# A change to a kernel

A Trainium2 kernel in raw Bass. Each change is traced through the code before it is run; then its result is given, and at the end why.

## The kernel

This version passes the check below. Parts that the changes do not touch are left out, as marked.

~~~python
from contextlib import ExitStack
import numpy as np
import concourse.bass as bass
from concourse import mybir
# ... lines 5 to 10 stand in the diff
P = 128
T = 2048
DM = 128
C = 512
NCH = T // C
TILES = C // P
HEADS, DH, WIN = 8, 64, 64
HP = HEADS // 2
# ... lines 19 to 21 left out
NS = 64
L = 64
NL = T // L
# ... lines 25 to 30 stand in the diff
SS_SHIFT = 20
LOG_EXP_SET = 6
def shape_constants():
    f = np.float32
# ... lines 35 to 52 left out
    ident = np.eye(P)
    centre = ident - 1.0 / DM
    mean = np.full((P, P), 1.0 / DM)
    heads = (i[:, None] // DH == i[None, :] // DH) * 1.0
    flip = ((i[:, None] < L) & (i[:, None] + i[None, :] == L - 1)) * 1.0
    taps = np.tile(L - 1.0 - np.arange(L)[None, :], (P, 1))
# ... lines 59 to 73 stand in the diff
OUTPUT = PAIR_OUT + HEADS - 1
DRAIN = OUTPUT - HEADS + 1
def macaron_kernel(nc, ins, out, stages="FSFMUM"):
    with ExitStack() as ctx:
        arena = ctx.enter_context(nc.sbuf_tensor("arena", [P, 53200], F32))
        top = [0]
        def cols(n):
            a = arena[:, top[0]:top[0] + n]
            top[0] += n
            return a
        def sem(name):
            return ctx.enter_context(nc.semaphore(name))
        X = cols(T)
        YA, YB = cols(T + 4), cols(T + 4)
# ... lines 88 to 94 stand in the diff
        SSMP = cols(SSM_COLS + 2 * DM)
        work = top[0]
        ident, centre, mean, heads_sum, flip = [CST[:, k * P:(k + 1) * P] for k in range(5)]
        o = 5 * P
# ... lines 99 to 104 stand in the diff
        w1 = WM[:, 0:2 * HID]
        w2 = WM[:, 2 * HID:2 * HID + 3 * DM].rearrange("p (k n) -> p k n", k=3)
# ... lines 107 to 126 left out
        top[0] = work + 9 * C
# ... lines 128 to 132 left out
        top[0] = work + C
        A64 = cols(DM * NL).rearrange("p (d c) -> p d c", c=NL)
        top[0] = work + 9 * C
        E = cols(DM * NS)
        UH = cols(DM * NL).rearrange("p (d c) -> p d c", c=NL)
        SS = cols(DM * NL).rearrange("p (d c) -> p d c", c=NL)
        SSO = SS.rearrange("p d c -> p (d c)")[:, 0:T]
        assert top[0] <= 53200
# ... lines 141 to 161 stand in the diff
            "wa_in", "wm_in", "hc_in", "v_carry", "v_shift", "moe_w_in", "moe_s_in", "unit_in", "x_out")]
        table_dve, table_act, kt_prod, kt_weighed, kt_sum, kt_exp, kt_done, gt_prod, gt_exp, gt_done = [sem(n) for n in (
            "table_dve", "table_act", "kt_prod", "kt_weighed", "kt_sum", "kt_exp", "kt_done", "gt_prod", "gt_exp", "gt_done")]
        mask_done, pool_init, x_ffn, x_ssm, x_unit = [sem(n) for n in (
            "mask_done", "pool_init", "x_ffn", "x_ssm", "x_unit")]
        e_exp, e_prod, e_done, u_mm, u_evac, state_mm, state_evac, state_scan = [sem(n) for n in (
# ... lines 168 to 175 stand in the diff
            "cen", "sq", "var", "log", "rstd", "mid", "out")]
        mlp_out, yb_ready = sem("mlp_out"), sem("yb_ready")
        copied, swap_in = sem("copied"), (sem("swap_q_in"), sem("swap_k_in"))
        proj, rotated, rot_sum, halo, no_keys, sq_done, ss_mm, ss_log, ss_rstd, unit_done = [sem(n) for n in (
            "proj", "rotated", "rot_sum", "halo", "no_keys", "sq_done", "ss_mm", "ss_log", "ss_rstd", "unit_done")]
        v_mm, v_evac, s_mm, s_max, s_sub, p_exp, pt_mm, pt_evac, o_mm, o_rec, o_norm = [sem(n) for n in (
# ... lines 182 to 189 stand in the diff
            for s in mine:
                eng.sem_inc(s, CREDIT)
        plan, norms, seen = [], 0, {"F": 0, "S": 0, "M": 0, "U": 0}
        for kind in stages:
# ... lines 194 to 199 stand in the diff
                return
            kind, _, run = plan[k - 1]
            if kind == "F":
                eng.wait_ge(x_ffn, run + 1)
# ... lines 204 to 210 stand in the diff
            count = 2 * NCH * call
            def run(steps, new, old, after=lambda t: None):
                for t in steps:
                    def at(k):
                        chunk = new if t >= k else old
# ... lines 216 to 221 left out
            run(range(DRAIN), None, ((NCH - 1) * C, d * NCH + (count + NCH - 1)), draining)
# ... lines 223 to 226 left out
        def _(sp):
            sp.dma_start(CST, ins["cst"]).then_inc(cst_in, 16)
            sp.dma_start(X, ins["x"]).then_inc(x_in, 16)
            sp.dma_start(WA, ins["wa"][0]).then_inc(wa_in, 16)
            sp.dma_start(ON.rearrange("p t n -> p (t n)"), ins["mask"]).then_inc(mask_in, 16)
# ... lines 232 to 237 stand in the diff
            for k, (kind, norm0, run) in enumerate(plan):
                if kind == "F":
                    call = run
                    sp.wait_ge(pool_init, 3 * (call + 1))
                    need(sp, ln_out, norm0 + NCH)
                    def step(t, at):
                        if at(0):
# ... lines 245 to 250 left out
                            for block in range(4):
                                to, frm = block * 32, (block ^ 1) * 32
# ... lines 253 to 259 left out
                if kind == "S":
# ... lines 261 to 263 left out
                    sp.dma_start(kernel_dram.ap(), KC).then_inc(kernel_out, 16)
                    sp.wait_ge(kernel_out, 16)
                    sp.dma_start(TG[0:L], bass.AP(kernel_dram.ap().tensor, 0, [[1, L], [2 * L - 1, DM], [1, L]])).then_inc(toeplitz_in, 16)
                    if "M" in stages:
                        sp.wait_ge(x_ssm, NCH)
                        load_experts()
                if kind == "M":
                    if run == 0 and "S" not in stages:
                        load_experts()
                    x_whole(sp, k)
# ... lines 274 to 279 stand in the diff
            x_whole(sp, len(plan))
            sp.dma_start(out, X).then_inc(x_out, 16)
            sp.wait_ge(x_out, 16)
        @block.tensor
# ... lines 284 to 290 stand in the diff
                need(pe, ln_sq, n0 + (c + 1))
                mm(bank[4 + c][:], mean, sq[:, c % 2], start=True, stop=True).then_inc(ln_var, 1)
# ... lines 293 to 317 left out
            def attention(call, d, n1):
# ... lines 319 to 387 left out
                def step(t, at):
# ... lines 389 to 406 left out
            def mlp(call, d, n1):
                def hidden(j, c, g):
                    k0, m = HBLK[j]
                    need(pe, hm_done, g * 3 + (j - 2))
                    for half in range(2):
                        last = mm(bank[2 * j + half][0:m, :], w1[:, half * HID + k0:half * HID + k0 + m],
                                  H2[:, bass.ds(c, C)], start=True, stop=True)
                    last.then_inc(ag_mm, 1)
# ... lines 415 to 419 left out
                g0 = d * NCH + 2 * NCH * call
# ... lines 421 to 431 left out
            def ssm(norm0):
# ... lines 433 to 462 left out
                for q in range(NCH):
                    for k in range(8):
                        last = mm(bank[4 + q][:, k * L:(k + 1) * L], YS[0:L, 8 * q + k, :], flip[0:L, 0:L], start=True, stop=True)
                    last.then_inc(yt_mm, 1)
                for q in range(NCH):
# ... lines 468 to 511 stand in the diff
                    pe.wait_ge(rms_sq, c + 1)
                    if c >= 2:
                        pe.wait_ge(rms_sqrt, c - 1)
                    mm(bank[6 + c % 2][:], mean, sq[:, c % 2], start=True, stop=True).then_inc(rms_mm, 1)
# ... lines 516 to 531 left out
            for k, (kind, norm0, run) in enumerate(plan):
# ... lines 533 to 544 left out
                elif kind == "M":
                    mixture(norm0, run)
                elif kind == "U":
                    unit(norm0)
        @block.scalar
# ... lines 550 to 556 stand in the diff
                    engine=mybir.EngineType.Activation))
            def norm_square(n0, c):
                need(act, ln_cen, n0 + (c + 1))
                need(act, ln_var, n0 + (c - 1))
                A(sq[:, c % 2], bank[c][:], ACT.Square).then_inc(ln_sq, 1)
            def norm_root(n0, c):
                need(act, ln_var, n0 + (c + 1))
                need(act, ln_rstd, n0 + (c - 1))
                A(lt[:, c % 2], bank[4 + c][:], ACT.Ln, bias=eps_c).then_inc(ln_log, 1)
# ... lines 566 to 586 left out
            def attention(call, d, n1):
# ... lines 588 to 618 left out
                def step(t, at):
# ... lines 620 to 653 left out
            def ssm(norm0):
# ... lines 655 to 664 left out
                for q in range(8):
                    act.wait_ge(u_mm, q + 1)
                    A(UH[0:L, :, 4 * q:4 * q + 4], bank[q % 4][0:L, :].rearrange("p (c d) -> p d c", d=DM),
                      ACT.Copy).then_inc(u_evac, 1)
                tables()
                act.wait_ge(state_mm, 8)
                for q in range(8):
                    act.wait_ge(y_mm, q + 1)
                    A(YS[0:L, :, 16 * q:16 * q + 16], bank[q % 4][0:L, :].rearrange("p (d c) -> p c d", c=NL),
                      ACT.Copy).then_inc(y_evac, 1)
                for q in range(NCH):
# ... lines 676 to 692 stand in the diff
                for c in range(NCH):
                    if c >= 2:
                        act.wait_ge(rms_mm, c - 1)
                    A(sq[:, c % 2], YB[:, c * C:(c + 1) * C], ACT.Square).then_inc(rms_sq, 1)
                for c in range(NCH):
                    act.wait_ge(rms_mm, c + 1)
                    A(H2[:, c * C:(c + 1) * C], bank[6 + c % 2][:], ACT.Sqrt, bias=zero_c).then_inc(rms_sqrt, 1)
# ... lines 700 to 707 left out
            for k, (kind, norm0, run) in enumerate(plan):
# ... lines 709 to 726 left out
                elif kind == "U":
                    unit(norm0)
                    log_exp_table()
        @block.vector
        def _(dve):
# ... lines 732 to 738 stand in the diff
            def across(v, n):
                return v.unsqueeze(1).to_broadcast([v.shape[0], n, v.shape[1]])
            def small_tables():
                dve.wait_ge(ssm_in, 16)
                TT(cb, prm_c, prm_b, ALU.mult).then_inc(table_dve, 1)
                TT(cb_t[L:P], prm_c_t[L:P], prm_b_t[L:P], ALU.mult).then_inc(table_dve, 1)
                dve.wait_ge(table_dve, 2)
                dve.wait_ge(table_act, 4)
                nc.vector.tensor_scalar(a_c, a_c, edt, -1.0, ALU.mult, ALU.mult).then_inc(table_dve, 1)
# ... lines 748 to 785 left out
            def attention(call, d, draining):
                def rotate(u, c, g):
                    k = u % 2
                    chunk = bass.ds(c, C)
# ... lines 790 to 820 left out
                def residual(c, g):
                    need(dve, wo_mm, g + 1)
                    for p0, p1, shift in halves:
                        to = bass.ds(c + shift, C)
                        last = TT(YB[p0:p1, to], bank[7][p0:p1, :], YA[p0:p1, to], ALU.add)
                    last.then_inc(yb_ready, 1)
                def step(t, at):
# ... lines 828 to 843 left out
            def mlp(call, d):
# ... lines 845 to 850 left out
                def residual(c, g):
                    need(dve, w2_mm, g * 3 + 3)
                    for p0, p1, shift in halves:
                        to = bass.ds(c + shift, C)
# ... lines 855 to 857 left out
                g0 = d * NCH + 2 * NCH * call
# ... lines 859 to 864 left out
            def ssm(norm0):
# ... lines 866 to 876 left out
                for q in range(8):
# ... lines 878 to 880 left out
                    if q % 4 == 3:
# ... lines 882 to 884 left out
                        nc.vector.tensor_tensor_scan(flat(UH), flat(A64), flat(SS), 0.0, ALU.mult, ALU.add).then_inc(state_scan, 1)
                for q in range(NCH):
                    c = slice(q * C, (q + 1) * C)
                    dve.wait_ge(wout_mm, q + 1)
                    STT(out=SSO[:, c], in0=bank[q][:], scalar=b_out, in1=YB[:, c], op0=ALU.add, op1=ALU.add).then_inc(ssm_sum, 1)
# ... lines 890 to 939 stand in the diff
                    dve.wait_ge(rms_sqrt, c + 1)
                    nc.vector.tensor_scalar(r, r, 1e-8, None, ALU.add).then_inc(rms_dve, 1)
                    dve.wait_ge(rms_dve, 2 * c + 1)
                    nc.vector.reciprocal(r, r).then_inc(rms_dve, 1)
                    dve.wait_ge(rms_dve, 2 * c + 2)
                    TT(r, YB[:, c * C:(c + 1) * C], r, ALU.mult).then_inc(xn_done, 1)
                for c in range(NCH + 1):
# ... lines 947 to 951 left out
                    if c:
                        cc, b = slice((c - 1) * C, c * C), (c - 1) % 2
# ... lines 954 to 960 left out
            for k, (kind, norm0, run) in enumerate(plan):
# ... lines 962 to 993 left out
                elif kind == "M":
                    mixture(run)
                elif kind == "U":
                    unit()
# ... lines 998 to 1007 stand in the diff
                    wide = lambda v: v.unsqueeze(2).to_broadcast([L, 32, L])
                    for q in range(4):
                        nc.gpsimd.tensor_tensor(TG[L:P, 32 * q:32 * q + 32, :], wide(a_t[L:P, 32 * q:32 * q + 32]),
                                                decays[L:P].unsqueeze(1).to_broadcast([L, 32, L]), ALU.mult).then_inc(gt_prod, 1)
                    for q in range(4):
                        pool.wait_ge(gt_exp, q + 1)
                        v = TG[L:P, 32 * q:32 * q + 32, :]
                        nc.gpsimd.tensor_tensor(v, v, wide(cb_t[L:P, 32 * q:32 * q + 32]), ALU.mult).then_inc(gt_done, 1)
# ... lines 1016 to 1023 left out
                with pool.Fori(0, 2) as d:
                    need(pool, s_mm, (d + 2 * run) * (NCH * 8))
                    zeros = zero_c.unsqueeze(2).to_broadcast([P, HP, WIN])
# ... lines 1027 to 1037 left out
def kernel(**inputs):
# ... lines 1039 to 1062 left out
    ssm = np.concatenate([la, b_, c_, col(a["L0_attn_log_dt"]), col(a["L0_attn_D_param"]), col(a["L0_attn_ln_gamma"]),
                          col(a["L0_attn_ln_beta"]), col(a["L0_attn_b_out"]),
                          by_state(la), by_state(b_), by_state(c_),
                          np.tile(a["L0_attn_log_dt"][None, :], (P, 1)), a["L0_attn_W_out"].T], 1)
# ... lines 1067 to 1086 left out
~~~

## The check

Each version is built for the chip and then run in the instruction-level simulator with its race detector on. The run must end, and the outputs must be finite and agree with the reference within bounds. A version can fail by a data race, a semaphore race, a deadlock, NaN or inf, wrong values, a read of memory that it has not written, or a refusal by the build. The simulator fills memory that was never written with NaN and refuses most reads of bytes that still belong to an earlier tile. The race detector takes semaphore waits and drains, with what follows from them, as order. Queue order serves between TensorE's matmuls and transposes, except in the row-tile case below; on another engine it does not order a compute instruction's write after an earlier compute instruction's read, whatever the distance. It also counts as data races, when nothing orders them, two engines on one PSUM bank and 32-partition quadrant, reads included; two matmuls from different row tiles of one tiling mode into one bank and quadrant; and two Pool instructions in which different Q7 cores both read or both write the same 16 partitions, the cores being counted from each operand's start partition. A wait on an engine's compute instruction covers its earlier compute instructions. Most reads of SBUF or PSUM bytes last written under another tensor's name are refused, padding included.

## Change 1, to the kernel above

~~~diff
--- before.py
+++ after.py
@@ -5,6 +5,7 @@
 F32 = mybir.dt.float32
 BF16 = mybir.dt.bfloat16
 U32 = mybir.dt.uint32
+I32 = mybir.dt.int32
 ALU = mybir.AluOpType
 ACT = mybir.ActivationFunctionType
 AX = mybir.AxisListType
@@ -25,6 +26,10 @@
 NE, MH = 8, 512
 MB = MH // P
 VW = DH + 1
+NT = 2 * T // P + NE - 1
+ROW = DM + 2
+REGION = T
+SLOTS = NE * REGION + (NT + 1) * P
 LN_EPS = 1e-5
 CREDIT = 4
 LN2 = float(np.log(2.0))
@@ -59,15 +64,21 @@
     decays = taps + 1.0
     back = -(L - 1.0 - i[:, None] % L)
     expert = np.tile(np.arange(NE)[None, :], (P, 1))
+    earlier = (i[:, None] < i[None, :]) * 1.0
+    counts = np.tile(P * np.arange(TILES * NCH)[None, :], (P, 1))
+    slots = np.tile(np.arange(NT)[None, :], (P, 1))
+    token = i[:, None] + P * np.arange(TILES * NCH)[None, :]
+    spare = 2.0 * T + i[:, None]
     cols = [ident, centre, mean, heads, flip, taps, decays, expert, back,
             np.full((P, 1), LN_EPS), np.full((P, 1), 2.0 ** (SS_SHIFT - 84)),
-            np.full((P, 1), 0.5 * SS_SHIFT * LN2), np.zeros((P, 1))]
+            np.full((P, 1), 0.5 * SS_SHIFT * LN2), np.zeros((P, 1)),
+            earlier, np.ones((P, P)), counts, slots, token, i[:, None], spare]
     return rot, mask.astype(f), np.concatenate(cols, 1).astype(f)
 NPRM_A, NPRM_M = 4, 9
 WA_COLS = 3 * INNER + HP * DM + NPRM_A
 WM_COLS = 2 * HID + 3 * DM + NPRM_M
 SSM_COLS = 3 * NS + 5 + 3 * DM + DM + DM
-ROUTER_STEPS = 13
+ROUTE_STEPS, RANK_STEPS, MAP_STEPS = 10, 8, 25
 ROTATE, SCALE, SCORES, PROBS, VALUES = 1, 2, 3, 4, 5
 PROJECT_V, FIRST_V = VALUES - 1, 2
 PAIR_OUT = VALUES + 2
@@ -88,7 +99,7 @@
         H2 = cols(T)
         ROT = cols(4 * T).rearrange("p (k t) -> p k t", k=4)
         WA, WM = cols(WA_COLS), cols(WM_COLS)
-        CST = cols(5 * P + 2 * L + NE + 5)
+        CST = cols(7 * P + 2 * L + NE + 5 + 2 * T // P + NT + 2)
         MASK = cols(T // 2).bitcast(BF16)
         IDENTB = cols(P // 2).bitcast(BF16)
         R = cols(2 * NE * MH)
@@ -99,6 +110,12 @@
         taps, decays, expert_id = CST[:, o:o + L], CST[:, o + L:o + 2 * L], CST[:, o + 2 * L:o + 2 * L + NE]
         o += 2 * L + NE
         back, eps_c, tiny_c, unshift_c, zero_c = [CST[:, o + k:o + k + 1] for k in range(5)]
+        o += 5
+        earlier, ones = CST[:, o:o + P], CST[:, o + P:o + 2 * P]
+        o += 2 * P
+        counts, slot_ids = CST[:, o:o + T // P], CST[:, o + T // P:o + T // P + NT]
+        o += T // P + NT
+        token_ids, row_id, spare_row = CST[:, o:o + T // P], CST[:, o + T // P:o + T // P + 1], CST[:, o + T // P + 1:o + T // P + 2]
         w_qkv = WA[:, 0:3 * INNER]
         w_o = WA[:, 3 * INNER:3 * INNER + HP * DM].rearrange("p (h n) -> p h n", h=HP)
         prm_a = WA[:, WA_COLS - NPRM_A:WA_COLS]
@@ -141,21 +158,39 @@
         YS = E[:, 0:DM * NL].rearrange("p (c d) -> p c d", d=DM)
         YT = E[:, DM * NL:DM * NL + T]
         top[0] = work + 9 * C
-        HB = cols(2 * MB * C).rearrange("p (b k n) -> p b k n", b=2, k=MB)
-        ACC, TMP = cols(C), cols(2 * C).rearrange("p (b n) -> p b n", b=2)
         MB1, MB2, WR = cols(NE * MB), cols(NE * DM), cols(NE)
-        PB, WTS, OH, OH2, TOPV = [cols(T // P * NE).rearrange("p (t e) -> p t e", e=NE) for _ in range(5)]
+        by_tile = lambda n: cols(T // P * n).rearrange("p (t e) -> p t e", e=n)
+        PB, MINE, PRE, TOPV, IDXF = [by_tile(NE) for _ in range(5)]
+        OH = cols(T // P * 2 * NE).rearrange("p (t k e) -> p t k e", k=2, e=NE)
         TOPI = cols(T // P * NE).bitcast(U32).rearrange("p (t e) -> p t e", e=NE)
-        IDXF = cols(T // P * NE).rearrange("p (t e) -> p t e", e=NE)
         RM, RSUM = cols(T // P), cols(T // P)
+        SLOTF = by_tile(2)
+        SLOT = cols(T // P * 2).bitcast(U32).rearrange("p (t k) -> p t k", k=2)
+        RUN, CNT, HAVE, LAST, FIRST, ROW0, FILL = [cols(NE) for _ in range(7)]
+        OVER = cols(NE * T // P).rearrange("p (e t) -> p e t", e=NE)
+        MAPA, MAPB = [cols(NT * NE).rearrange("p (s e) -> p s e", e=NE) for _ in range(2)]
+        TILE_E, TILE_ROW, TILE_FILL, VALID, SPARE = [cols(NT) for _ in range(5)]
+        TILE_EI, TILE_EO, TILE_EB, TILE_ROWI = [cols(NT).bitcast(I32) for _ in range(4)]
+        XTOK = cols(T // P * ROW).rearrange("p (t n) -> p t n", n=ROW)
+        XG = cols(4 * ROW).rearrange("p (b n) -> p b n", b=4)
+        XT = cols(2 * P).rearrange("p (b n) -> p b n", b=2)
+        W1E, HB, GT = [cols(2 * MH).rearrange("p (b n) -> p b n", b=2) for _ in range(3)]
+        YO = cols(4 * DM).rearrange("p (b n) -> p b n", b=4)
+        DST, DSTF = cols(4).bitcast(U32), cols(8)
+        shared = top[0]
+        YC = cols(2 * T).rearrange("p (k t n) -> p k t n", k=2, n=DM)
+        ACC = cols(2 * C).rearrange("p (b n) -> p b n", b=2)
+        top[0] = shared
         WU = cols(2 * 256 + 2 * DM + 7)
         UV = cols(8 * C).rearrange("p (b k n) -> p b k n", b=2, k=4)
         assert top[0] <= 53200
         TG = R.rearrange("p (d i) -> p d i", i=L)
-        MW1 = R[:, 0:NE * MH].rearrange("p (e n) -> p e n", e=NE)
-        MW2 = R[:, NE * MH:2 * NE * MH].rearrange("p (e k n) -> p e k n", e=NE, k=MB)
+        MW1, MW2 = R[:, 0:NE * MH], R[:, NE * MH:2 * NE * MH]
+        ZEROS = R[:, 0:SLOTS * ROW // P // 8]
         bank = [ctx.enter_context(nc.psum_tensor(f"bank{i}", [P, C], F32)) for i in range(8)]
         kernel_dram = nc.dram_tensor("ssm_kernel", [P, 2 * L - 1], F32, kind="Internal")
+        rows_dram = nc.dram_tensor("moe_rows", [SLOTS, ROW], F32, kind="Internal")
+        outs_dram = nc.dram_tensor("moe_outs", [2 * T + NT * P, DM], F32, kind="Internal")
         x_in, cst_in, rot_in, mask_in, ssm_in, kernel_out, toeplitz_in, e_in = [sem(n) for n in (
             "x_in", "cst_in", "rot_in", "mask_in", "ssm_in", "kernel_out", "toeplitz_in", "e_in")]
         wa_in, wm_in, hc_in, v_carry, v_shift, moe_w_in, moe_s_in, unit_in, x_out = [sem(n) for n in (
@@ -168,8 +203,11 @@
             "e_exp", "e_prod", "e_done", "u_mm", "u_evac", "state_mm", "state_evac", "state_scan")]
         y_mm, y_evac, yt_mm, yt_evac, wout_mm, ssm_sum = [sem(n) for n in (
             "y_mm", "y_evac", "yt_mm", "yt_evac", "wout_mm", "ssm_sum")]
-        router_mm, router_dve, router_exp, router_top = [sem(n) for n in (
-            "router_mm", "router_dve", "router_exp", "router_top")]
+        router_mm, route_dve, router_exp, rank_mm, rank_dve, xtok_mm, xtok_done, rows_zero, rows_cleared, rows_out = [sem(n) for n in (
+            "router_mm", "route_dve", "router_exp", "rank_mm", "rank_dve", "xtok_mm", "xtok_done", "rows_zero", "rows_cleared", "rows_out")]
+        map_dve, xt_mm, xt_done, w1_done, h_bias, dst_step, dst_done, y_done, acc_dve = [sem(n) for n in (
+            "map_dve", "xt_mm", "xt_done", "w1_done", "h_bias", "dst_step", "dst_done", "y_done", "acc_dve")]
+        rows_in, outs_out, outs_in = [[sem(f"{n}_{b}") for b in range(4)] for n in ("rows_in", "outs_out", "outs_in")]
         rms_sq, rms_mm, rms_sqrt, rms_dve, xn_done, uv_mm, uv_silu, gated, uo_mm, unit_sum = [sem(n) for n in (
             "rms_sq", "rms_mm", "rms_sqrt", "rms_dve", "xn_done", "uv_mm", "uv_silu", "gated", "uo_mm", "unit_sum")]
         ln_cen, ln_sq, ln_var, ln_log, ln_rstd, ln_mid, ln_out = [sem("ln_" + n) for n in (
@@ -182,8 +220,7 @@
             "v_mm", "v_evac", "s_mm", "s_max", "s_sub", "p_exp", "pt_mm", "pt_evac", "o_mm", "o_rec", "o_norm")]
         ot_mm, ot_evac, wo_mm = sem("ot_mm"), sem("ot_evac"), sem("wo_mm")
         ag_mm, gl_done, hm_done, w2_mm = sem("ag_mm"), sem("gl_done"), sem("hm_done"), sem("w2_mm")
-        h_mm, h_gelu, o2_mm, o2_bias, o2_weighed, o2_acc, acc_mm, x_moe = [sem(n) for n in (
-            "h_mm", "h_gelu", "o2_mm", "o2_bias", "o2_weighed", "o2_acc", "acc_mm", "x_moe")]
+        h_mm, h_gelu, o2_mm, acc_mm, x_moe = [sem(n) for n in ("h_mm", "h_gelu", "o2_mm", "acc_mm", "x_moe")]
         def need(eng, s, n):
             eng.wait_ge(s, n + CREDIT)
         def give_credit(eng, mine):
@@ -194,6 +231,8 @@
             plan.append((kind, norms, seen[kind]))
             norms += {"F": 3, "S": 2, "M": 1, "U": 1}[kind] * NCH
             seen[kind] += 1
+        def uses(b, run, t):
+            return run * len(range(b, NT, 4)) + len(range(b, t, 4))
         def x_whole(eng, k):
             if k == 0:
                 eng.wait_ge(x_in, 16)
@@ -204,7 +243,7 @@
             elif kind == "S":
                 eng.wait_ge(x_ssm, NCH)
             elif kind == "M":
-                need(eng, x_moe, NCH * (run + 1))
+                eng.wait_ge(x_moe, NCH * (run + 1))
             else:
                 eng.wait_ge(x_unit, NCH)
         def attention_steps(eng, call, d, step, draining=lambda t: None):
@@ -232,6 +271,12 @@
             sp.dma_start(SSMP[:, 0:SSM_COLS], ins["ssm"]).then_inc(ssm_in, 16)
             sp.dma_start(ROT, ins["rot"]).then_inc(rot_in, 16)
             sp.dma_start(WM, ins["wm"][0]).then_inc(wm_in, 16)
+            if "M" in stages:
+                sp.wait_ge(rows_zero, 1)
+                part = SLOTS // 8
+                for k in range(8):
+                    sp.dma_start(rows_dram.ap()[k * part:(k + 1) * part].rearrange("(p r) n -> p (r n)", p=P),
+                                 ZEROS).then_inc(rows_cleared, 16)
             def load_experts():
                 sp.dma_start(MW1, ins["mw1"]).then_inc(moe_w_in, 16)
                 sp.dma_start(MW2, ins["mw2"]).then_inc(moe_w_in, 16)
@@ -274,6 +319,21 @@
                     sp.dma_start(MB1, ins["mb1"]).then_inc(moe_s_in, 16)
                     sp.dma_start(MB2, ins["mb2"].partition_broadcast(P)).then_inc(moe_s_in, 16)
                     sp.dma_start(WR, ins["mwr"]).then_inc(moe_s_in, 16)
+                    sp.wait_ge(rows_out, 2 * T // P * 16 * (run + 1))
+                    sp.wait_ge(map_dve, MAP_STEPS * (run + 1))
+                    for t in range(NT):
+                        g = run * NT + t
+                        row = sp.value_load(TILE_ROWI[0:1, t:t + 1], min_val=0, max_val=SLOTS - P)
+                        if t >= 4:
+                            sp.wait_ge(xt_mm, g - 3)
+                            sp.wait_ge(dst_done, g - 3)
+                        sp.dma_start(XG[:, t % 4], rows_dram.ap()[bass.ds(row, P), :]).then_inc(rows_in[t % 4], 16)
+                    for b in range(4):
+                        sp.wait_ge(outs_out[b], uses(b, run, NT) * 16)
+                    for c in range(NCH):
+                        for k in range(2):
+                            of = outs_dram.ap()[k * T + c * C:k * T + (c + 1) * C].rearrange("(t p) n -> p t n", p=P)
+                            sp.dma_start(YC[:, k, c * TILES:(c + 1) * TILES], of).then_inc(outs_in[c], 16)
                 if kind == "U":
                     x_whole(sp, k)
                     sp.dma_start(WU, ins["unit"]).then_inc(unit_in, 16)
@@ -284,7 +344,7 @@
         def _(pe):
             mm = nc.tensor.matmul
             give_credit(pe, [ln_cen, ln_var, proj, ss_mm, v_mm, s_mm, pt_mm, o_mm, ot_mm, wo_mm,
-                             ag_mm, w2_mm, h_mm, o2_mm, acc_mm])
+                             ag_mm, w2_mm])
             def centred(src, c):
                 mm(bank[c][:], centre, src[:, c * C:(c + 1) * C], start=True, stop=True).then_inc(ln_cen, 1)
             def variance(n0, c):
@@ -468,44 +528,72 @@
                     pe.wait_ge(yt_evac, q + 1)
                     mm(bank[q][:], w_out, YT[:, q * C:(q + 1) * C], start=True, stop=True).then_inc(wout_mm, 1)
             def mixture(norm0, moe):
+                pe.wait_ge(moe_s_in, 48 * (moe + 1))
+                def route(c):
+                    need(pe, ln_out, norm0 + c + 1)
+                    for t in range(TILES):
+                        at = c * C + t * P
+                        last = mm(bank[4 + c][:, t * NE:(t + 1) * NE], YB[:, at:at + P], WR, start=True, stop=True)
+                    last.then_inc(router_mm, 1)
+                    for t in range(TILES):
+                        at = c * C + t * P
+                        last = nc.tensor.transpose(bank[c][:, t * P:(t + 1) * P], YB[:, at:at + P], ident)
+                    last.then_inc(xtok_mm, 1)
+                def rank(c):
+                    pe.wait_ge(route_dve, ROUTE_STEPS * (NCH * moe + c + 1))
+                    mine = MINE[:, c * TILES:(c + 1) * TILES].rearrange("p t e -> p (t e)")
+                    n = TILES * NE
+                    mm(bank[4 + c][:, n:2 * n], earlier, mine, start=True, stop=True)
+                    mm(bank[4 + c][:, 2 * n:3 * n], ones, mine, start=True, stop=True).then_inc(rank_mm, 1)
+                for c in range(NCH):
+                    route(c)
+                    if c:
+                        rank(c - 1)
+                rank(NCH - 1)
                 pe.wait_ge(moe_w_in, 32)
-                pe.wait_ge(moe_s_in, 48 * (moe + 1))
-                need(pe, ln_out, norm0 + NCH)
-                for t in range(T // P):
-                    last = mm(bank[7][:, t * NE:(t + 1) * NE], YB[:, t * P:(t + 1) * P], WR, start=True, stop=True)
-                last.then_inc(router_mm, 1)
-                def hidden(e, c, g):
+                pe.wait_ge(map_dve, MAP_STEPS * (moe + 1))
+                def take(t, g):
+                    pe.wait_ge(rows_in[t % 4], uses(t % 4, moe, t + 1) * 16)
+                    if t < 2:
+                        pe.wait_ge(xtok_done, NCH * (moe + 1))
+                    else:
+                        pe.wait_ge(xt_done, g - 1)
+                    nc.tensor.transpose(bank[t % 2][:, 0:P], XG[:, t % 4, 0:DM], ident).then_inc(xt_mm, 1)
+                def hidden(t, g):
+                    pe.wait_ge(xt_done, g + 1)
+                    pe.wait_ge(w1_done, g + 1)
+                    if t >= 2:
+                        pe.wait_ge(h_bias, g - 1)
                     for j in range(MB):
-                        need(pe, h_gelu, g * (NE * MB) + (e * MB + j - MB + 1))
-                        mm(bank[j][:], MW1[:, e, j * P:(j + 1) * P], YB[:, bass.ds(c, C)], start=True, stop=True).then_inc(h_mm, 1)
-                def expert_out(e, g):
-                    need(pe, h_gelu, g * (NE * MB) + (e + 1) * MB)
-                    need(pe, o2_bias, g * NE + (e - 1))
+                        last = mm(bank[2 + t % 2][:, j * P:(j + 1) * P], W1E[:, t % 2, j * P:(j + 1) * P], XT[:, t % 2],
+                                  start=True, stop=True)
+                    last.then_inc(h_mm, 1)
+                def expert_out(t, g):
+                    at = pe.value_load(TILE_EI[0:1, t:t + 1], min_val=0, max_val=(NE - 1) * MH)
+                    pe.wait_ge(h_gelu, g + 1)
+                    if t >= 2:
+                        pe.wait_ge(y_done, g - 1)
+                    for j in range(MB):
+                        last = mm(bank[4 + t % 2][:, 0:DM], GT[:, t % 2, j * P:(j + 1) * P], MW2[:, bass.ds(at + j * DM, DM)],
+                                  start=(j == 0), stop=(j == MB - 1))
+                    last.then_inc(o2_mm, 1)
+                g0 = NT * moe
+                take(0, g0)
+                take(1, g0 + 1)
+                for t in range(NT + 1):
+                    if t < NT:
+                        hidden(t, g0 + t)
+                    if t + 2 < NT:
+                        take(t + 2, g0 + t + 2)
+                    if t:
+                        expert_out(t - 1, g0 + t - 1)
+                for c in range(NCH):
+                    pe.wait_ge(acc_dve, 3 * (NCH * moe + c + 1))
+                    if c >= 2:
+                        pe.wait_ge(x_moe, NCH * moe + c - 1)
                     for t in range(TILES):
-                        for j in range(MB):
-                            last = mm(bank[4 + e % 2][:, t * P:(t + 1) * P], HB[:, e % 2, j, t * P:(t + 1) * P], MW2[:, e, j],
-                                      start=(j == 0), stop=(j == MB - 1))
-                    last.then_inc(o2_mm, 1)
-                def transpose_sum(g):
-                    need(pe, o2_acc, g * NE + NE)
-                    need(pe, x_moe, g)
-                    for t in range(TILES):
-                        last = nc.tensor.transpose(bank[6][:, t * P:(t + 1) * P], ACC[:, t * P:(t + 1) * P], ident)
+                        last = nc.tensor.transpose(bank[6 + c % 2][:, t * P:(t + 1) * P], ACC[:, c % 2, t * P:(t + 1) * P], ident)
                     last.then_inc(acc_mm, 1)
-                def chunk(c, g, before):
-                    for e in range(NE):
-                        hidden(e, c, g)
-                        if e > 0:
-                            if e == 1 and before is not None:
-                                transpose_sum(before)
-                            expert_out(e - 1, g)
-                        elif before is not None:
-                            expert_out(NE - 1, before)
-                chunk(0, NCH * moe, None)
-                with pe.Fori(0, NCH - 1) as i:
-                    chunk(i * C + C, i + (NCH * moe + 1), i + NCH * moe)
-                expert_out(NE - 1, NCH * moe + NCH - 1)
-                transpose_sum(NCH * moe + NCH - 1)
             def unit(norm0):
                 pe.wait_ge(unit_in, 16)
                 for c in range(NCH):
@@ -550,7 +638,7 @@
         def _(act):
             A = nc.scalar.activation
             give_credit(act, [v_carry, ln_sq, ln_log, ln_rstd, copied, sq_done, ss_log, ss_rstd, v_evac, p_exp, pt_evac,
-                              ot_evac, gl_done, h_gelu])
+                              ot_evac, gl_done])
             def log_exp_table():
                 act.add_instruction(mybir.InstLoadActFuncSet(
                     act_func_set_id=LOG_EXP_SET, name=nc.get_next_instruction_name(),
@@ -676,17 +764,31 @@
                     act.wait_ge(yt_mm, q + 1)
                     A(YT[:, q * C:(q + 1) * C], bank[4 + q][:], ACT.Copy).then_inc(yt_evac, 1)
             def mixture(moe):
-                act.wait_ge(moe_s_in, 48 * (moe + 1))
-                act.wait_ge(router_dve, ROUTER_STEPS * moe + 2)
-                A(PB, PB, ACT.Exp, bias=zero_c).then_inc(router_exp, 1)
-                with act.Fori(0, NCH) as i:
-                    g = i + NCH * moe
-                    for e in range(NE):
-                        need(act, o2_mm, g * NE + (e - 1))
-                        for j in range(MB):
-                            need(act, h_mm, g * (NE * MB) + (e * MB + j + 1))
-                            A(HB[:, e % 2, j], bank[j][:], ACT.Gelu_apprx_tanh,
-                              bias=MB1[:, e * MB + j:e * MB + j + 1]).then_inc(h_gelu, 1)
+                for c in range(NCH):
+                    k = NCH * moe + c
+                    act.wait_ge(xtok_mm, k + 1)
+                    if moe and c == 0:
+                        act.wait_ge(rows_out, 2 * T // P * 16 * moe)
+                    A(XTOK[:, c * TILES:(c + 1) * TILES, 0:DM], bank[c][:].rearrange("p (t n) -> p t n", n=DM),
+                      ACT.Copy).then_inc(xtok_done, 1)
+                    act.wait_ge(route_dve, ROUTE_STEPS * k + 2)
+                    v = PB[:, c * TILES:(c + 1) * TILES]
+                    A(v, v, ACT.Exp, bias=zero_c).then_inc(router_exp, 1)
+                def take(t, g):
+                    act.wait_ge(xt_mm, g + 1)
+                    if t >= 2:
+                        act.wait_ge(h_mm, g - 1)
+                    A(XT[:, t % 2], bank[t % 2][:, 0:P], ACT.Copy).then_inc(xt_done, 1)
+                g0 = NT * moe
+                take(0, g0)
+                take(1, g0 + 1)
+                for t in range(NT):
+                    act.wait_ge(h_bias, g0 + t + 1)
+                    if t >= 2:
+                        act.wait_ge(o2_mm, g0 + t - 1)
+                    A(GT[:, t % 2], HB[:, t % 2], ACT.Gelu_apprx_tanh, bias=zero_c).then_inc(h_gelu, 1)
+                    if t + 2 < NT:
+                        take(t + 2, g0 + t + 2)
             def unit(norm0):
                 act.wait_ge(unit_in, 16)
                 need(act, ln_out, norm0 + NCH)
@@ -732,7 +834,7 @@
             TT = nc.vector.tensor_tensor
             STT = nc.vector.scalar_tensor_tensor
             give_credit(dve, [v_shift, ln_mid, ln_out, mlp_out, yb_ready, rotated, unit_done, s_max, s_sub, o_rec, o_norm,
-                              hm_done, o2_bias, o2_weighed, o2_acc, x_moe])
+                              hm_done])
             halves = ((0, DH, 0), (DH, P, 1))
             def wide(v, n):
                 return v.unsqueeze(2).to_broadcast([v.shape[0], v.shape[1], n])
@@ -890,50 +992,143 @@
                     dve.wait_ge(ssm_sum, 4 + q)
                     TT(X[:, c], X[:, c], SSO[:, c], ALU.add).then_inc(x_ssm, 1)
             def mixture(moe):
-                n = [ROUTER_STEPS * moe]
-                def chained(instruction):
-                    instruction.then_inc(router_dve, 1)
+                n = [0]
+                def chained(instruction, s):
+                    instruction.then_inc(s, 1)
                     n[0] += 1
-                    dve.wait_ge(router_dve, n[0])
-                rt = bank[7][:, 0:T // P * NE].rearrange("p (t e) -> p t e", e=NE)
-                dve.wait_ge(router_mm, moe + 1)
-                chained(nc.vector.tensor_reduce(RM, rt, AX.X, ALU.max))
-                chained(TT(PB, rt, wide(RM, NE), ALU.subtract))
-                dve.wait_ge(router_exp, moe + 1)
-                chained(nc.vector.tensor_reduce(RSUM, PB, AX.X, ALU.add))
-                chained(nc.vector.reciprocal(RSUM, RSUM))
-                chained(TT(PB, PB, wide(RSUM, NE), ALU.mult))
-                for t in range(T // P):
-                    last = nc.vector.max(TOPV[:, t], PB[:, t])
-                chained(last)
-                for t in range(T // P):
-                    last = nc.vector.max_index(TOPI[:, t], TOPV[:, t], PB[:, t])
-                chained(last)
-                chained(nc.vector.tensor_copy(IDXF, TOPI))
-                for k, oh in enumerate((WTS, OH)):
-                    chained(TT(oh, across(expert_id, T // P), IDXF[:, :, k:k + 1].to_broadcast([P, T // P, NE]), ALU.is_equal))
-                    chained(TT(oh, oh, TOPV[:, :, k:k + 1].to_broadcast([P, T // P, NE]), ALU.mult))
-                chained(TT(WTS, WTS, OH, ALU.add))
-                assert n[0] == ROUTER_STEPS * (moe + 1)
-                with dve.Fori(0, NCH) as i:
-                    g = i + NCH * moe
-                    tiles = lambda a: a.rearrange("p (t n) -> p t n", t=TILES)
-                    for e in range(NE):
-                        tmp = TMP[:, e % 2]
-                        need(dve, o2_mm, g * NE + (e + 1))
-                        TT(tiles(tmp), tiles(bank[4 + e % 2][:]), across(MB2[:, e * DM:(e + 1) * DM], TILES), ALU.add).then_inc(o2_bias, 1)
-                        need(dve, o2_bias, g * NE + (e + 1))
-                        w = WTS[:, bass.ds(i * TILES, TILES), e:e + 1].to_broadcast([P, TILES, DM])
-                        if e == 0:
-                            need(dve, acc_mm, g)
-                        TT(tiles(tmp if e else ACC), tiles(tmp), w, ALU.mult).then_inc(o2_weighed if e else o2_acc, 1)
-                        if e:
-                            need(dve, o2_weighed, g * (NE - 1) + e)
-                            TT(ACC, ACC, tmp, ALU.add).then_inc(o2_acc, 1)
-                        need(dve, o2_acc, g * NE + (e + 1))
-                    need(dve, acc_mm, g + 1)
-                    c = bass.ds(i * C, C)
-                    STT(out=X[:, c], in0=bank[6][:], scalar=0.5, in1=X[:, c], op0=ALU.mult, op1=ALU.add).then_inc(x_moe, 1)
+                    dve.wait_ge(s, n[0])
+                w = TILES * NE
+                part = lambda c, m: bank[4 + c][:, m * w:(m + 1) * w].rearrange("p (t e) -> p t e", e=NE)
+                def route(c):
+                    k = NCH * moe + c
+                    n[0] = ROUTE_STEPS * k
+                    tt = slice(c * TILES, (c + 1) * TILES)
+                    dve.wait_ge(router_mm, k + 1)
+                    chained(nc.vector.tensor_reduce(RM[:, tt], part(c, 0), AX.X, ALU.max), route_dve)
+                    chained(TT(PB[:, tt], part(c, 0), wide(RM[:, tt], NE), ALU.subtract), route_dve)
+                    dve.wait_ge(router_exp, k + 1)
+                    chained(nc.vector.tensor_reduce(RSUM[:, tt], PB[:, tt], AX.X, ALU.add), route_dve)
+                    chained(nc.vector.reciprocal(RSUM[:, tt], RSUM[:, tt]), route_dve)
+                    chained(TT(PB[:, tt], PB[:, tt], wide(RSUM[:, tt], NE), ALU.mult), route_dve)
+                    for t in range(c * TILES, (c + 1) * TILES):
+                        last = nc.vector.max(TOPV[:, t], PB[:, t])
+                    chained(last, route_dve)
+                    for t in range(c * TILES, (c + 1) * TILES):
+                        last = nc.vector.max_index(TOPI[:, t], TOPV[:, t], PB[:, t])
+                    chained(last, route_dve)
+                    chained(nc.vector.tensor_copy(IDXF[:, tt], TOPI[:, tt]), route_dve)
+                    each = expert_id.unsqueeze(1).unsqueeze(1).to_broadcast([P, TILES, 2, NE])
+                    chained(TT(OH[:, tt], each, IDXF[:, tt, 0:2].unsqueeze(3).to_broadcast([P, TILES, 2, NE]), ALU.is_equal), route_dve)
+                    chained(TT(MINE[:, tt], OH[:, tt, 0], OH[:, tt, 1], ALU.add), route_dve)
+                    assert n[0] == ROUTE_STEPS * (k + 1)
+                def rank(c):
+                    k = NCH * moe + c
+                    n[0] = RANK_STEPS * k
+                    tt = slice(c * TILES, (c + 1) * TILES)
+                    if moe and c == 0:
+                        dve.wait_ge(rows_out, 2 * T // P * 16 * moe)
+                    nc.vector.tensor_copy(XTOK[:, tt, DM:DM + 1], token_ids[:, tt].unsqueeze(2))
+                    nc.vector.tensor_copy(XTOK[:, tt, DM + 1:DM + 2], IDXF[:, tt, 0:1])
+                    dve.wait_ge(rank_mm, k + 1)
+                    for t in range(c * TILES, (c + 1) * TILES):
+                        if t == 0:
+                            last = nc.vector.tensor_scalar(PRE[:, 0], expert_id, float(REGION), None, ALU.mult)
+                        else:
+                            last = TT(PRE[:, t], part((t - 1) // TILES, 2)[:, (t - 1) % TILES], PRE[:, t - 1], ALU.add)
+                        chained(last, rank_dve)
+                    chained(TT(PB[:, tt], part(c, 1), PRE[:, tt], ALU.add), rank_dve)
+                    chained(TT(OH[:, tt], OH[:, tt], PB[:, tt].unsqueeze(2).to_broadcast([P, TILES, 2, NE]), ALU.mult), rank_dve)
+                    chained(nc.vector.tensor_reduce(SLOTF[:, tt], OH[:, tt], AX.X, ALU.add), rank_dve)
+                    chained(nc.vector.tensor_copy(SLOT[:, tt], SLOTF[:, tt]), rank_dve)
+                    assert n[0] == RANK_STEPS * (k + 1)
+                def update(c):
+                    cc = slice(c * C, (c + 1) * C)
+                    dve.wait_ge(acc_mm, NCH * moe + c + 1)
+                    STT(out=X[:, cc], in0=bank[6 + c % 2][:], scalar=0.5, in1=X[:, cc], op0=ALU.mult, op1=ALU.add).then_inc(x_moe, 1)
+                def tile_map():
+                    n[0] = MAP_STEPS * moe
+                    chained(TT(RUN, part(NCH - 1, 2)[:, TILES - 1], PRE[:, T // P - 1], ALU.add), map_dve)
+                    chained(STT(out=CNT, in0=expert_id, scalar=-float(REGION), in1=RUN, op0=ALU.mult, op1=ALU.add), map_dve)
+                    chained(TT(OVER, wide(CNT, T // P), across(counts, NE), ALU.is_gt), map_dve)
+                    chained(nc.vector.tensor_reduce(HAVE, OVER, AX.X, ALU.add), map_dve)
+                    chained(nc.vector.tensor_tensor_scan(LAST, ones[:, 0:NE], HAVE, 0.0, ALU.mult, ALU.add), map_dve)
+                    chained(TT(FIRST, LAST, HAVE, ALU.subtract), map_dve)
+                    chained(STT(out=ROW0, in0=FIRST, scalar=-float(P), in1=PRE[:, 0], op0=ALU.mult, op1=ALU.add), map_dve)
+                    chained(STT(out=FILL, in0=FIRST, scalar=float(P), in1=CNT, op0=ALU.mult, op1=ALU.add), map_dve)
+                    chained(TT(MAPA, wide(slot_ids, NE), across(LAST, NT), ALU.is_ge), map_dve)
+                    chained(nc.vector.tensor_reduce(TILE_E, MAPA, AX.X, ALU.add), map_dve)
+                    chained(nc.vector.tensor_scalar(TILE_E, TILE_E, float(NE - 1), None, ALU.min), map_dve)
+                    chained(TT(MAPA, wide(TILE_E, NE), across(expert_id, NT), ALU.is_equal), map_dve)
+                    for of, to, step in ((ROW0, TILE_ROW, float(P)), (FILL, TILE_FILL, -float(P))):
+                        chained(TT(MAPB, MAPA, across(of, NT), ALU.mult), map_dve)
+                        chained(nc.vector.tensor_reduce(to, MAPB, AX.X, ALU.add), map_dve)
+                        chained(STT(out=to, in0=slot_ids, scalar=step, in1=to, op0=ALU.mult, op1=ALU.add), map_dve)
+                    chained(nc.vector.tensor_copy(TILE_ROWI, TILE_ROW), map_dve)
+                    for to, size in ((TILE_EI, MH), (TILE_EO, DM), (TILE_EB, MB)):
+                        chained(nc.vector.tensor_scalar(to, TILE_E, float(size), None, ALU.mult), map_dve)
+                    chained(nc.vector.tensor_scalar(VALID, TILE_FILL, row_id, None, ALU.is_gt), map_dve)
+                    chained(nc.vector.tensor_scalar(SPARE, slot_ids, float(P), spare_row, ALU.mult, ALU.add), map_dve)
+                    chained(STT(out=SPARE, in0=VALID, scalar=0.0, in1=SPARE, op0=ALU.is_equal, op1=ALU.mult), map_dve)
+                    assert n[0] == MAP_STEPS * (moe + 1), n[0]
+                for c in range(NCH):
+                    route(c)
+                    if c:
+                        rank(c - 1)
+                rank(NCH - 1)
+                tile_map()
+                g0 = NT * moe
+                dve.wait_ge(moe_w_in, 32)
+                def weights(t, g):
+                    at = dve.value_load(TILE_EI[0:1, t:t + 1], min_val=0, max_val=(NE - 1) * MH)
+                    if t >= 2:
+                        dve.wait_ge(h_mm, g - 1)
+                    nc.vector.tensor_copy(W1E[:, t % 2], MW1[:, bass.ds(at, MH)]).then_inc(w1_done, 1)
+                def hidden_bias(t, g):
+                    at = dve.value_load(TILE_EB[0:1, t:t + 1], min_val=0, max_val=(NE - 1) * MB)
+                    dve.wait_ge(h_mm, g + 1)
+                    if t >= 2:
+                        dve.wait_ge(h_gelu, g - 1)
+                    by_block = lambda a: a.rearrange("p (j n) -> p j n", j=MB)
+                    TT(by_block(HB[:, t % 2]), by_block(bank[2 + t % 2][:]), wide(MB1[:, bass.ds(at, MB)], P), ALU.add).then_inc(h_bias, 1)
+                def out_bias(t, g):
+                    at = dve.value_load(TILE_EO[0:1, t:t + 1], min_val=0, max_val=(NE - 1) * DM)
+                    dve.wait_ge(o2_mm, g + 1)
+                    if t >= 4:
+                        dve.wait_ge(outs_out[t % 4], uses(t % 4, moe, t) * 16)
+                    TT(YO[:, t % 4], bank[4 + t % 2][:, 0:DM], MB2[:, bass.ds(at, DM)], ALU.add).then_inc(y_done, 1)
+                def destination(t, g):
+                    dve.wait_ge(rows_in[t % 4], uses(t % 4, moe, t + 1) * 16)
+                    if t >= 4:
+                        dve.wait_ge(outs_out[t % 4], uses(t % 4, moe, t) * 16)
+                    d = DSTF[:, t % 4:t % 4 + 1]
+                    nc.vector.tensor_scalar(d, XG[:, t % 4, DM + 1:DM + 2], TILE_E[:, t:t + 1], float(T), ALU.not_equal, ALU.mult).then_inc(dst_step, 1)
+                    dve.wait_ge(dst_step, 2 * g + 1)
+                    nc.vector.tensor_scalar(d, d, XG[:, t % 4, DM:DM + 1], VALID[:, t:t + 1], ALU.add, ALU.mult).then_inc(dst_step, 1)
+                    dve.wait_ge(dst_step, 2 * g + 2)
+                    TT(DST[:, t % 4:t % 4 + 1], d, SPARE[:, t:t + 1], ALU.add).then_inc(dst_done, 1)
+                weights(0, g0)
+                weights(1, g0 + 1)
+                for t in range(NT + 1):
+                    if t < NT:
+                        destination(t, g0 + t)
+                        hidden_bias(t, g0 + t)
+                    if t + 2 < NT:
+                        weights(t + 2, g0 + t + 2)
+                    if t:
+                        out_bias(t - 1, g0 + t - 1)
+                for c in range(NCH):
+                    k = NCH * moe + c
+                    tt = slice(c * TILES, (c + 1) * TILES)
+                    dve.wait_ge(outs_in[c], 32 * (moe + 1))
+                    for j in range(2):
+                        TT(YC[:, j, tt], YC[:, j, tt], TOPV[:, tt, j:j + 1].to_broadcast([P, TILES, DM]), ALU.mult).then_inc(acc_dve, 1)
+                    dve.wait_ge(acc_dve, 3 * k + 2)
+                    if c >= 2:
+                        dve.wait_ge(acc_mm, k - 1)
+                    TT(ACC[:, c % 2].rearrange("p (t n) -> p t n", n=DM), YC[:, 0, tt], YC[:, 1, tt], ALU.add).then_inc(acc_dve, 1)
+                    if c:
+                        update(c - 1)
+                update(NCH - 1)
             def unit():
                 for c in range(NCH):
                     r = H2[:, c * C:(c + 1) * C]
@@ -998,10 +1193,34 @@
         @block.gpsimd
         def _(pool):
             give_credit(pool, [rot_sum, halo])
+            def mixture(moe):
+                pool.wait_ge(rows_cleared, 8 * 16)
+                for c in range(NCH):
+                    k = NCH * moe + c
+                    pool.wait_ge(xtok_done, k + 1)
+                    pool.wait_ge(rank_dve, RANK_STEPS * (k + 1))
+                    for t in range(c * TILES, (c + 1) * TILES):
+                        for j in range(2):
+                            nc.gpsimd.indirect_dma_start(
+                                out=rows_dram.ap(), out_offset=bass.IndirectOffsetOnAxis(ap=SLOT[:, t, j:j + 1], axis=0),
+                                in_=XTOK[:, t], in_offset=None).then_inc(rows_out, 16)
+                for t in range(NT):
+                    g = moe * NT + t
+                    pool.wait_ge(dst_done, g + 1)
+                    pool.wait_ge(y_done, g + 1)
+                    nc.gpsimd.indirect_dma_start(
+                        out=outs_dram.ap(), out_offset=bass.IndirectOffsetOnAxis(ap=DST[:, t % 4:t % 4 + 1], axis=0),
+                        in_=YO[:, t % 4], in_offset=None).then_inc(outs_out[t % 4], 16)
+            if "M" in stages:
+                nc.gpsimd.memset(ZEROS, 0.0).then_inc(rows_zero, 1)
             pool.wait_ge(cst_in, 16)
             for k, (kind, norm0, run) in enumerate(plan):
                 ffns = sum(before == "F" for before, _, _ in plan[:k])
+                if kind == "M":
+                    mixture(run)
                 if kind == "S":
+                    if "M" in stages:
+                        pool.wait_ge(rows_cleared, 8 * 16)
                     if ffns:
                         need(pool, halo, HP * 2 * NCH * ffns)
                     pool.wait_ge(table_dve, 6)
~~~

### Trace

1. Hunks in order.
 - I32 is added.
 - NT=39, ROW=130, REGION=2048, SLOTS=16384+5120=21504.
 - CST gains `earlier`, ones, counts, slots, token, row and spare columns.
 - The M buffers after `work + 9*C` are rebuilt, with YC/ACC overlapping WU/UV.
 - ZEROS aliases R, and the DRAM tensors `moe_rows` and `moe_outs` are new.
 - Some of the old M semaphores go, with all the M credits, and x_moe is waited without credit.
 - SP clears the rows, loads 39 tiles and reads the outputs back.
 - PE, ACT and DVE get a routed mixture.
 - Pool gets the memset, two scatter loops and a `rows_cleared` wait in S.

2. Constants. The host writes 640+64+64+8+5+128+128+16+39+16+1+1=1110 columns; `cols(7*P+2*L+NE+5+32+NT+2)` is 896+128+8+5+32+39+2=1110. The slices follow the concatenation order, `counts` through `spare_row`.

3. Space. From `work+9*C`, M takes 1064 for MB1/MB2/WR. Running totals are 2184 through SLOT, 3343 through the tile maps, 5423 after XTOK, 9795 after DSTF, and 14915 after YC and ACC. S takes 8192+4096+4096=16384 from the same base, so it remains the larger. CST growth of 329 moves both up. HID is not printed, so the full total cannot be formed; the assert covers it.

4. Clearing. `part=2688` rows is 21 rows per partition, 21*130=2730 columns, and ZEROS is 21504*130/128/8=2730. Eight DMAs raise `rows_cleared` to 128, and Pool waits 128 before scattering. No row is left unwritten.

5. R reuse. ZEROS shares bytes with TG. Pool's TG[64:128] writes come after its `rows_cleared` wait, which also settles the Q7 core shift against the 128-partition memset. What of SP's DMA into `TG[0:L]`? SP issues it after `kernel_out`, and the Trainium skill's DMA page says a shared queue does not order DMAs. In the printed lines SP never waits on `rows_cleared`. KC's producers, the body of `tables()` and SP's lines 261 to 263 are left out. An order could come through Pool's wait, gt_prod and ACT before kt_exp, or could be absent. In time the clear is over long before, since a whole F stage precedes it. This stays open on hidden lines.

6. Routing, chunk 0. PE waits ln_out, writes bank 4 columns 0..31 and transposes into bank 0. DVE reduces and subtracts (route_dve 2), ACT exponentiates, DVE continues to 10; the listing counts 10. `rank(0)` waits 10 before writing bank 4 columns 32..95, so DVE is done reading that bank. `rank` on DVE makes 4+4=8. Chunk 1 reads bank 4's totals for t=4 while PE works in banks 5 or 6. For t=15 bank 7 is used, and tile_map reads it before PE passes `map_dve`. No bank is shared in time.

7. Tile map. Chained steps: 12, then 2*3, 1, 3, 3 =25=MAP_STEPS. HAVE is ceil(count/128), LAST the inclusive sum, and TILE_E counts LAST<=slot, capped at 7. Row = e*2048+(slot-FIRST)*128. A trailing slot 38 with FIRST 16 gives 14336+2816=17152, inside SLOTS-P. VALID is fill > row, so trailing tiles are all invalid.

8. Destinations. Valid: token, plus 2048 if the expert is not the first choice. Invalid: 4096+128*slot+p, at most 9087 of 9088 rows. Every destination is unique, and rows 0..4095 are all written, so YC reads only written bytes. Invalid rows hold zeros or old tokens and stay finite.

9. Tile pipeline, slots. XG: at t=4 SP waits xt_mm>=1 and dst_done>=1, so tile 0 is consumed. PE's `take(2)` waits xt_done g-1=1. `hidden(2)` waits h_bias 1; ACT's `take(2)` waits h_mm 1; `weights(2)` waits h_mm 1; gelu(2) waits o2_mm 1; expert_out(2) waits y_done 1. Each releases exactly tile 0. YO and DST at t=4 wait outs_out[0]>=16. DSTF reuse follows the same wait, since that scatter follows dst_done.

10. Deadlock? PE runs take0, take1, hidden0, take2, hidden1, take3, expert_out0. DVE runs weights0,1, dest0, bias0, weights2, dest1, bias1, weights3, out0. ACT runs take0,1, gelu0, take2, gelu1. At t=2 PE's `take(4)` needs SP's tile 4, hence dst_done 1, which DVE gave at t=0. At t=38 no further take is made, and iteration 39 only finishes tile 38. Every need points backwards.

11. Semaphores. `uses(0,0,39)`=10 and `uses(3,0,39)`=9; SP waits each in full. rows_in slot b is raised again only after PE and DVE passed the former value. rows_out reaches 32*16=512 per run; run 1's first increment follows ACT's and DVE's waits for 512. outs_in gives 32 per chunk and run.

12. Layout. Transposed XG gives [DM, token]; MW1 at e*512 gives hidden blocks; MB1 at e*4 broadcasts over tokens; GT blocks as weights with MW2 at e*512+j*128 give [token, DM]. MB2 is added before the TOPV scaling. PB's overwrite by ranks leaves TOPV intact. The sum is transposed and scaled by 0.5. The arithmetic matches the dense form with top-2 weights.

13. Combine. acc_dve: two products, wait 3k+2, then the sum makes 3(k+1), which PE awaits. c=2 waits acc_mm k-1 for ACC and x_moe c-1 for bank 6. UV/WU load after x_moe is full, so YC and ACC are finished; run 1's YC follows x_unit.

14. Legality. Only DVE, ACT and PE touch PSUM, with one PSUM input per DVE op; Pool uses SBUF and DRAM only. The OH operands have three free dims. Many `value_load` calls use registers; the Trainium skill does not say how many exist.

15. Weighing. No certain fault appears. The riskiest access is SP's write to `TG[0:L]` against the clearing DMAs' reads, whose ordering would lie in omitted lines; Pool's `rows_cleared` wait closes its own half. The second risk is the 64 unordered scatters of a run into `moe_rows`, whose slots are distinct by the rank construction. The forecast is a pass, with a data race as the main alternative.

Verdict before the run: it passes the check (chance of passing: 60 in 100).

### Result

The version passed the check. It also gave the right result on a Trainium2 chip.

## Why change 1 passed

A near version failed with a data race:

~~~text
RaceCondition: Single-core race (core 0)
WRITE(moe_outs) without proper synchronization with prior op WRITE(moe_outs) that updates outs_out_0 to 16, but this WRITE only waited on outs_out_0 >= 0. Both are SDMA packets (numbered per (queue, engine) ring, over the whole run, in the order their producers registered them): prior is packet #32 on SWDGE queue 0 (qPoolDynamic) engine 9; current is packet #34 on SWDGE queue 0 (qPoolDynamic) engine 9: same ring (engine 9), but no packet from #32 up to (not including) #34 carries DMB or WB, and a bit on the later packet itself orders nothing before it. Remedy: DMB or WB on the earlier packet ( [cut]
[cut]
~~~

From that version to this one:

~~~diff
--- before.py
+++ after.py
@@ -191,5 +191,5 @@
         kernel_dram = nc.dram_tensor("ssm_kernel", [P, 2 * L - 1], F32, kind="Internal")
         rows_dram = nc.dram_tensor("moe_rows", [SLOTS, ROW], F32, kind="Internal")
-        outs_dram = nc.dram_tensor("moe_outs", [2 * T + P, DM], F32, kind="Internal")
+        outs_dram = nc.dram_tensor("moe_outs", [2 * T + NT * P, DM], F32, kind="Internal")
         x_in, cst_in, rot_in, mask_in, ssm_in, kernel_out, toeplitz_in, e_in = [sem(n) for n in (
             "x_in", "cst_in", "rot_in", "mask_in", "ssm_in", "kernel_out", "toeplitz_in", "e_in")]
@@ -1068,6 +1068,6 @@
                         chained(nc.vector.tensor_scalar(to, TILE_E, float(size), None, ALU.mult), map_dve)
                     chained(nc.vector.tensor_scalar(VALID, TILE_FILL, row_id, None, ALU.is_gt), map_dve)
-                    chained(nc.vector.tensor_scalar(SPARE, VALID, -1.0, 1.0, ALU.mult, ALU.add), map_dve)
-                    chained(nc.vector.tensor_scalar(SPARE, SPARE, spare_row, None, ALU.mult), map_dve)
+                    chained(nc.vector.tensor_scalar(SPARE, slot_ids, float(P), spare_row, ALU.mult, ALU.add), map_dve)
+                    chained(STT(out=SPARE, in0=VALID, scalar=0.0, in1=SPARE, op0=ALU.is_equal, op1=ALU.mult), map_dve)
                     assert n[0] == MAP_STEPS * (moe + 1), n[0]
                 for c in range(NCH):
~~~

The tightest place is the scatter of expert outputs into `moe_outs`. Pool issues 39 `indirect_dma_start` per run, and nothing waits between one and the next for the earlier one's completion; `dst_done` and `y_done` come from DVE, and DVE waits `outs_out` only for the same buffer four tiles back. So the row numbers themselves must keep the writes apart.

Valid rows go to token, or 2048 + token, each once. Invalid rows are sent by `SPARE`, now `slot_ids` times 128 plus `spare_row`, kept only where `VALID` is 0: row 4096 + 128*slot + p. `[2 * T + NT * P, DM]` gives 9088 rows, and the largest index is 4096 + 4864 + 127 = 9087. No row is named twice within a run.

The near version sent invalid rows to `spare_row` alone, rows 4096 to 4223, in a tensor with one spare block. Two partly filled tiles with the same invalid partition then wrote the same row with no order between them. The message reports exactly this: a WRITE of `moe_outs` against an earlier WRITE counted by `outs_out_0`, with a wait of only >= 0. The rule, that DMAs on one ring do not order their writes, stands in the message and in the Trainium skill's DMA page.

The trace in hindsight. The forecast was right. Step 8 decided it: unique destinations, at most 9087 of 9088 rows, recounted and true. The last step nevertheless ranks the `TG[0:L]` clear and the `moe_rows` scatters as riskiest and omits `moe_outs`, where the near version broke.

Two steps have false words. Step 6: "while PE works in banks 5 or 6"; DVE reads bank 4's totals for t=4 only after `rank_mm` shows PE's `rank(1)` in bank 5 complete, so PE can then be in banks 7 and 3 (`route(3)`) or 6 (`rank(2)`), still never in bank 4. Step 15: "the 64 unordered scatters of a run into `moe_rows`"; 16 token tiles times 2 make 32, as step 11's 512 = 32*16 implies.

Step 5 rested on left-out lines; the pass settles that doubt for the simulator. Step 3 left the space total to the assert, which held. Step 14's register doubt is settled by the build.

To carry over. When several scatters go out with no completion wait between them, check that no two name the same row, the dump rows for padding included, and that the tensor holds the largest index.
